# Two attention layers, one spiking, with a routed expert feed-forward network

A Trainium2 kernel in raw Bass, and a series of changes to it. Each change is traced through the code, then its result is given.

The kernel runs an attention stage, then a middle stage of spiking causal attention and routing, then expert and result stages, over `B` = 8 batches of 1024 tokens and 128 channels. In the middle stage the tensor engine walks the list `STAGE`; each job in `IN_RING` fills one of `RING` = 6 PSUM banks and raises `s_fill`, and the vector or scalar engine named by `taker` empties it and raises `s_taken`, which `free_bank` awaits before the bank is filled again. Router logits and running expert counts pass through `ps_logit` and `ps_sum`, handed between engines by `s_logit`, `s_less`, `s_exp`, `s_chosen`, `s_sum` and `s_pos`. The GpSimd queue scatters 64 tiles of rows into `rows_in` at the indices in `pos`, counted on `s_sent`. The expert stage waits for the full count before it uses `rows_in`, and the result stage writes the output.

## The inputs

The reference program's inputs, by name, type and shape:

~~~text
x: float32 [8, 128, 32, 32]
L0_conv_w_proj: float32 [128, 384]
L0_conv_b_proj: float32 [384]
L0_conv_w_out: float32 [128, 128]
L0_conv_b_out: float32 [128]
L1_attn_Wq: float32 [128, 128]
L1_attn_Wk: float32 [128, 128]
L1_attn_Wv: float32 [128, 128]
L1_ffn_Wr: float32 [128, 8]
L1_ffn_br: float32 [8]
L1_ffn_W1: float32 [8, 128, 512]
L1_ffn_b1: float32 [8, 512]
L1_ffn_W2: float32 [8, 512, 128]
L1_ffn_b2: float32 [8, 128]
~~~

## The kernel

This version passes the check below. Parts that the changes do not touch are left out, as marked.

~~~python
import concourse.bass as bass
from concourse import mybir
from contextlib import ExitStack
F32 = mybir.dt.float32
BF16 = mybir.dt.bfloat16
I32 = mybir.dt.int32
U32 = mybir.dt.uint32
ALU = mybir.AluOpType
ACT = mybir.ActivationFunctionType
AX = mybir.AxisListType
B, C, N = 8, 128, 1024
HEADS, DH = 8, 16
G = 2
HG = HEADS // G
GROWS = HG * DH
P = 128
KT = N // P
HALF = N // 2
TILES = B * KT
QK_SCALE = DH ** -0.5
Q_THRESH, K_THRESH, V_THRESH, MASK_THRESH = 0.25, 0.25, 0.3, 0.1
LN_EPS = 1e-5
E, HID = 8, 512
HC = HID // P
PARTS = 3
RUN_A = (0, 0, 3)
RUNS_B = [(0, 1, 2), (0, 2, 1)]
A, BB = 0, 64
RUN_ROWS = DH * 3
MROWS = 2
STEPS = UNITS = B * G
QB = HG * KT // 2
STACK_BUFS, TWIN_BUFS = 3, 2
STACK_DMAS, TWIN_DMAS = 9, 6
LEAD_DMAS = 4
BLOCKS = 2 * KT
S_BANKS, M_BANKS = 4, 3
S_KINDS = ("score", "proj", "v", "bias", "back", "mturn", "out")
M_KINDS = ("max", "oturn")
PROBS = 4
COPY_AT = (KT, 0)
AHEAD_FIRST, AHEAD_MAX = 22, 26
OUTS = 4
ROUNDS = ((0, 4), (1, 5), (2, 0), (3, 1), (4, 2), (5, 3))
# ... lines 45 to 65 left out
def job_order():
    placed = []
    def put(at, kind, args):
        placed.append((at, len(placed), kind, args))
    m = AHEAD_FIRST
    for t in range(STEPS * BLOCKS):
        maxima = min(2, 2 * UNITS * QB - m)
        put(10 * t, "block", (t // BLOCKS, t % BLOCKS, m, maxima))
        put(10 * t + 12, "pv", (t // BLOCKS, t % BLOCKS))
# ... lines 75 to 111 left out
def filled_by(job):
    kind, args = job
    return [job] if kind in S_KINDS + M_KINDS else [use for use, _, last in halves(job) if last]
def begun_by(job):
    kind, args = job
    return [job] if kind in S_KINDS + M_KINDS else [use for use, _, last in halves(job) if use[0] == "max" or not last]
ORDER = job_order()
USES = [use for job in ORDER for use in begun_by(job)]
S_USE = {use: n for n, use in enumerate(u for u in USES if u[0] in S_KINDS)}
M_USE = {use: n for n, use in enumerate(u for u in USES if u[0] in M_KINDS)}
# ... lines 122 to 130 left out
FILL = fill_counts()
# ... lines 132 to 138 left out
def stack_dmas(u):
    return STACK_DMAS * (u // STACK_BUFS + 1) - (LEAD_DMAS if u % STACK_BUFS == 0 else 0)
def twin_dmas(u):
    return TWIN_DMAS * (u // TWIN_BUFS + 1) - (LEAD_DMAS if u % TWIN_BUFS == 0 else 0)
def proj_place(n):
    return 1 - n // 2, n % 2
def attention_kernel(nc, sb, psum, sem, x, w_proj, b_proj, w_out, b_out, t_all, mv, ident, identb, parts_dram,
# ... lines 146 to 154 left out
    b_sum = sb("b_sum", [P, 1], F32)
    full = [[sb(f"full{s}{h}", [P, HALF], F32) for h in range(2)] for s in range(2)]
    rest = sb("rest", [P, HALF], F32)
    parts = [sb(f"parts{s}", [P, PARTS, N], BF16) for s in range(2)]
    stack_q = [sb(f"stack_q{i}", [P, 2, HG, HALF], BF16) for i in range(STACK_BUFS)]
    stack_k = [sb(f"stack_k{i}", [P, HG, N], BF16) for i in range(STACK_BUFS)]
    twin_q = [sb(f"twin_q{i}", [RUN_ROWS, 2, HG, HALF], BF16) for i in range(TWIN_BUFS)]
    twin_k = [sb(f"twin_k{i}", [RUN_ROWS, HG, HALF], BF16) for i in range(TWIN_BUFS)]
    v_sb = [sb(f"v_sb{i}", [P, KT, HEADS, 32], F32) for i in range(2)]
    probs = sb("probs", [P, PROBS, HG, HALF], F32)
    neg_half = [sb(f"neg_half{i}", [P, 2, QB], F32) for i in range(2)]
    neg_max = [sb(f"neg_max{i}", [P, QB], F32) for i in range(2)]
    m_parts = [sb(f"m_parts{i}", [P, MROWS, QB], BF16) for i in range(2)]
    m_rows = [sb(f"m_rows{i}", [MROWS * QB, P], BF16) for i in range(2)]
    o_sb = sb("o_sb", [P, 2, HALF], F32)
    inv = [sb(f"inv{i}", [P, KT // 2, HG], F32) for i in range(2)]
    o_t = sb("o_t", [P, KT, C], F32)
    o_n = sb("o_n", [P, 2, HALF], F32)
    stats = sb("stats_a", [P, KT, 6], F32)
    scratch = sb("scratch", [P, 1], F32)
    ring = [psum(f"ring{i}", [P, HALF], F32) for i in range(S_BANKS)]
    slot = [psum(f"slot{i}", [P, HALF], F32) for i in range(M_BANKS)]
    acc = psum("acc", [P, HALF], F32)
    s_w = sem("s_w")
    s_b = [sem(f"s_b{i}") for i in range(2)]
# ... lines 180 to 210 left out
    N_CONST = 4
    PARTS_DMAS = 2 * G
    PUT_DMAS = (2, 3, 2)
    def wait_filled(eng, use):
        by, count = FILL[use]
        eng.wait_ge((s_fill if use[0] in S_KINDS else m_fill)[by], count)
    def wait_taken(eng, use):
        if use[0] in S_KINDS:
            n = S_USE[use]
            eng.wait_ge(s_empty[n % S_BANKS], n // S_BANKS + 1)
        else:
            n = M_USE[use]
            eng.wait_ge(m_empty[n % M_BANKS], n // M_BANKS + 1)
    def block_parts(n):
        s, half = proj_place(n)
        cols = slice(half * HALF, (half + 1) * HALF)
        return full[s][half], [parts[s][:, c if s == 0 else PARTS - 1 - c, cols] for c in range(PARTS)]
    RUNS_AT_A = [(A, *RUN_A)]
    RUNS_AT_B = [(BB, *RUNS_B[0]), (BB + 2 * DH, *RUNS_B[1])]
    RUNS_TWIN = [(0, *RUNS_B[0]), (2 * DH, *RUNS_B[1])]
    def load_q(eng, dst, b, g, runs, halves, done):
        for row, cq, _, n in runs:
            for half in halves:
                eng.dma_start(dst[row:row + n * DH, half, :, :],
                              parts_dram[b % 2, 0, g, cq:cq + n].rearrange("c (d h) n -> (c d) h n", d=DH)
                              [:, :, half * HALF:(half + 1) * HALF]).then_inc(done, 16)
    def load_k(eng, dst, b, g, runs, done, keys=N):
        for row, _, ck, n in runs:
            eng.dma_start(dst[row:row + n * DH, :, :],
                          parts_dram[b % 2, 1, g, ck:ck + n].rearrange("c (d h) n -> (c d) h n", d=DH)
                          [:, :, 0:keys]).then_inc(done, 16)
    with nc.Block() as block:
        @block.sync
        def _(sp):
            def put(b, s, g, c0, n, cols, done):
                sp.dma_start(parts_dram[b % 2, s, g, c0:c0 + n].rearrange("c r n -> r c n")[:, :, cols],
                             parts[s][g * GROWS:(g + 1) * GROWS, c0:c0 + n, cols]).then_inc(done, 16)
# ... lines 248 to 261 left out
            def load_twin(u):
                i, b, g = u % TWIN_BUFS, u // G, u % G
                if u >= TWIN_BUFS:
                    wait_filled(sp, ("max", (2 * QB * (u - TWIN_BUFS + 1) - 1, 0)))
                load_k(sp, twin_k[i], b, g, RUNS_TWIN, s_twin[i], HALF)
                load_q(sp, twin_q[i], b, g, RUNS_TWIN, (0, 1), s_twin[i])
            def put_max_rows(q):
# ... lines 269 to 287 left out
            put(0, 1, 0, 1, 2, slice(0, N), s_put[0])
            put(0, 0, 0, 0, 2, slice(0, HALF), s_put[0])
            sp.wait_ge(s_put[0], 16 * PUT_DMAS[0])
            load_k(sp, stack_k[0], 0, 0, RUNS_AT_B, s_lead)
            load_k(sp, twin_k[0], 0, 0, RUNS_TWIN, s_lead, HALF)
            sp.wait_ge(s_early, 8)
            put(0, 0, 0, 0, 2, slice(HALF, N), s_put[1])
            sp.wait_ge(s_split, 4)
            put(0, 1, 0, 0, 1, slice(0, N), s_put[1])
# ... lines 297 to 338 left out
            def ones_rows(i):
                pool.memset(stack_k[i][32:64, :, :], 1.0).then_inc(s_ones, 1)
# ... lines 341 to 397 left out
        def _(pe):
            def free_bank(use):
                if use[0] in S_KINDS:
                    n = S_USE[use]
                    if n >= S_BANKS:
                        pe.wait_ge(s_empty[n % S_BANKS], n // S_BANKS)
                    return ring[n % S_BANKS]
                n = M_USE[use]
                if n >= M_BANKS:
                    pe.wait_ge(m_empty[n % M_BANKS], n // M_BANKS)
                return slot[n % M_BANKS]
# ... lines 409 to 415 left out
            def maximum(out, m, half):
# ... lines 417 to 419 left out
                if half:
                    rows = slice(BB, BB + RUN_ROWS)
                    return pe.matmul(out[:, :], stack_q[u % STACK_BUFS][rows, qhalf, h, cols],
                                     stack_k[u % STACK_BUFS][rows, h, HALF:N], start=True, stop=True)
                return pe.matmul(out[:, :], twin_q[u % TWIN_BUFS][:, qhalf, h, cols],
                                 twin_k[u % TWIN_BUFS][:, h, :], start=True, stop=True)
            def score(out, s, i, base, start):
                j, h = i // HG, i % HG
                half, kt = j // KT, j % KT
                rows = slice(base, base + RUN_ROWS + (MROWS if base == A else 0))
                return pe.matmul(out[:, :], stack_k[s % STACK_BUFS][rows, h, kt * P:(kt + 1) * P],
                                 stack_q[s % STACK_BUFS][rows, half, h, :], start=start, stop=not start)
# ... lines 432 to 471 left out
            for job in ORDER:
# ... lines 473 to 492 left out
                elif kind == "proj":
# ... lines 494 to 497 left out
                    if b == 0:
                        pe.wait_ge(s_perm, 1 if s else 2)
                    pe.matmul(out[:, :], w_qk[s][:, :], xp[b % 2][:, half * HALF:(half + 1) * HALF],
                              start=True, stop=True).then_inc(s_fill[0], 1)
                elif kind == "v":
                    b, half = args
                    w_v = w_all[:, :].rearrange("c (h t d) -> c h t d", t=3, d=DH)[:, :, 2, :]
                    for k in range(KT // 2):
                        tok = half * HALF + k * P
                        mm = pe.matmul(out[:, k * P:(k + 1) * P].rearrange("p (h d) -> p h d", d=DH),
                                       xp[b % 2][:, tok:tok + P], w_v, start=True, stop=True)
# ... lines 509 to 524 left out
                elif kind == "out":
# ... lines 526 to 529 left out
                    for q in range(2):
                        tok = (2 * k + q) * P
                        dst = out[:, q * C:(q + 1) * C]
                        pe.matmul(dst, o_n[:, k // 2, tok % HALF:tok % HALF + P], w_o[:, :], start=True, stop=False)
                        mm = pe.matmul(dst, xr[:, tok:tok + P], ident[:, :], start=False, stop=True)
                    mm.then_inc(s_fill[0], 1)
        @block.scalar
        def _(act):
            def copy_out(s, half):
                act.wait_ge(s_pv, s * BLOCKS + (half + 1) * KT)
                if s:
                    wait_filled(act, ("oturn", (s - 1, half)))
                act.activation(o_sb[:, half, :], acc[:, :], ACT.Copy).then_inc(s_osb, 1)
# ... lines 543 to 625 left out
        def _(dve):
# ... lines 627 to 635 left out
            def least(q):
                for use in last_maxima(q):
                    wait_taken(dve, use)
                dve.tensor_tensor(neg_max[q % 2][:, :], neg_half[q % 2][:, 0, :], neg_half[q % 2][:, 1, :],
                                  ALU.min).then_inc(s_least, 1)
            dve.wait_ge(s_b[0], 16 * G)
            dve.tensor_scalar(b_q[:, :], b_qk[0][:, :], QK_SCALE, None, ALU.mult).then_inc(s_bq, 1)
# ... lines 643 to 653 left out
                kind, args = job
                if kind in ("block", "solo"):
                    for use in filled_by(job):
                        if use[0] == "max":
                            maximum(use)
                            q = use[1][0] // QB
                            if use == last_maxima(q)[-1]:
                                least(q)
                elif kind == "oturn":
                    s, half = args
                    b, g = s // G, s % G
                    use, n = job, M_USE[job]
                    heads = slot[n % M_BANKS][:, :].rearrange("p (k h d) -> p k h d", h=HG, d=32)
                    if b and g == 0:
                        wait_filled(dve, ("back", (b - 1, half)))
                    wait_filled(dve, use)
                    dve.reciprocal(inv[half][:, :, :], heads[:, :, :, DH]).then_inc(s_inv, 1)
                    dve.wait_ge(s_inv, 2 * s + half + 1)
                    dve.tensor_tensor(o_t[:, half * (KT // 2):(half + 1) * (KT // 2), g * GROWS:(g + 1) * GROWS]
                                      .rearrange("p k (h d) -> p k h d", d=DH), heads[:, :, :, 0:DH],
                                      inv[half][:, :, :].unsqueeze(3).broadcast_to([P, KT // 2, HG, DH]),
                                      ALU.mult).then_inc(m_empty[n % M_BANKS], 1)
                elif kind == "stats":
                    b, k = args
                    wait_taken(dve, ("out", (b, k)))
                    if b:
                        dve.wait_ge(s_aggr, OUTS * (b - 1) + k + 1)
                    for t in range(2 * k, 2 * k + 2):
                        last = dve.bn_stats(stats[:, t, :], t_all[:, b * KT + t, :])
                    last.then_inc(s_stat, 1)
                elif kind == "aggr":
                    b, k = args
                    dve.wait_ge(s_stat, OUTS * b + k + 1)
                    for t in range(2 * k, 2 * k + 2):
                        last = dve.bn_aggr(mv[:, b * KT + t, :], stats[:, t, :])
                    last.then_inc(s_aggr, 1)
def tile_of(ap, n):
    return ap[:, bass.ds(n, 1), :].rearrange("p a s -> p (a s)")
RING = 6
MASKS = [(m, lo, min(lo + HALF, N)) for m in range(KT) for lo in range((m + 1) * P, N, HALF)]
SCORES = [("mask", i) for i in range(4)] + [("diag", 0)] + [("mask", i) for i in range(4, 7)] + [("diag", 1)]
SCORES += [("mask", i) for i in range(7, len(MASKS))]
ROW = C + 1
REGION = (TILES + 1) * P
SLOTS = TILES + E - 1
FILLERS = E + SLOTS - TILES
def round_jobs(r):
    jobs = []
    spikes = []
    if r + 1 < B:
        spikes = [("spike", r + 1, (s, half)) for s in range(2) for half in range(2)]
        spikes += [("spike_v", r + 1, j) for j in range(2)]
    if 0 <= r < B:
        for i, (kind, n) in enumerate(SCORES):
            jobs.append((kind, r, n))
            if i % 2 and spikes:
                jobs.append(spikes.pop(0))
            if i == 5 and r >= 2:
                jobs.append(("sum", r - 2, None))
        jobs.append(("count", r, 0))
    jobs += spikes
    if r + 2 < B:
        jobs += [("turn", r + 2, j) for j in range(2)]
    if r == B:
        jobs.append(("sum", r - 2, None))
    if r >= 1:
        jobs += [("turn2", r - 1, j) for j in range(2)]
    if 0 <= r < B:
        jobs.append(("count", r, 1))
    if r >= 1:
        jobs.append(("logit", r - 1, None))
    if r == B:
        jobs.append(("sum", r - 1, None))
    return jobs
STAGE = [("turn", 0, j) for j in range(2)]
STAGE += [job for r in range(-1, B + 1) for job in round_jobs(r)]
IN_RING = [job for job in STAGE if job[0] not in ("logit", "sum")]
PLACE = {job: n for n, job in enumerate(IN_RING)}
def taker(job):
    return "dve" if job[0] in ("spike", "spike_v", "diag", "count") else "act"
def taken_counts():
    done, counts = {"act": 0, "dve": 0}, {}
# ... lines 736 to 739 left out
TAKEN = taken_counts()
def paces(r):
    jobs = [job for job in round_jobs(r) if job in PLACE]
    return [jobs[k * len(jobs) // KT] for k in range(KT)]
POOL_Z, DVE_Z2 = 4, 4
def scalar_z(b):
    return (KT - POOL_Z) * (b == 2) + (KT * (b - 1) - POOL_Z) * (b > 2)
def middle_stage(nc, sb, psum, sem, w_raw, s_raw, wr, br, t_all, z_all, mv, var1, rstd1, power, z,
                 ident, rows_in, tails, p_max, gain, slot_expert,
                  slot_start, slot_row, tail_row, s_sent, s_tail, s_table, load_weights):
    w_t = sb("w_t", [P, 3, C], F32)
    w_r = sb("w_r", [P, E], F32)
    b_r = sb("b_r", [1, KT, E], F32)
    one_row = sb("one_row", [1, P], F32)
    shift1 = sb("shift1", [P, TILES], F32)
    stats = sb("stats", [P, KT, 6], F32)
    mv2 = sb("mv2", [P, TILES, 2], F32)
    var2 = sb("var2", [P, TILES], F32)
    rstd2 = sb("rstd2", [P, TILES], F32)
    shift2 = sb("shift2", [P, TILES], F32)
    zt = [sb(f"zt{i}", [P, N], F32) for i in range(2)]
    zt2 = [sb(f"zt2_{i}", [P, N], F32) for i in range(2)]
    spikes = [[sb(f"spikes{i}{s}", [P, N], BF16) for s in range(2)] for i in range(2)]
    spikes_v = [sb(f"spikes_v{i}", [P, KT, C], BF16) for i in range(2)]
    diag = [sb(f"diag{i}", [P, KT, P], BF16) for i in range(2)]
    mask = [sb(f"mask{i}", [P, KT, N], BF16) for i in range(2)]
    causal = sb("causal", [P, P], BF16)
    before = sb("before", [P, P], BF16)
    ones = sb("ones", [P, P], BF16)
    rank = sb("rank", [P, E], F32)
    chosen = [sb(f"chosen{i}", [P, KT + 1, E], BF16) for i in range(2)]
    logit = sb("logit", [P, KT, E], F32)
    prob = sb("prob", [P, KT, E], F32)
    work = sb("work", [P, KT, E], F32)
    place = sb("place", [P, KT, E], F32)
    above = sb("above", [P, KT, E], F32)
    own = sb("own", [P, KT, E], F32)
    col = [sb(f"col{i}", [P, KT], F32) for i in range(5)]
    run = [sb(f"run{i}", [P, E], F32) for i in range(2)]
    pos = sb("pos", [P, TILES], U32)
    region = sb("region", [P, E], F32)
    n_e = sb("n_e", [P, E], I32)
    tiles_i = sb("tiles_i", [P, E], I32)
    tiles_e = sb("tiles_e", [P, E], F32)
    end_e = sb("end_e", [P, E], F32)
    gap_e = sb("gap_e", [P, E], F32)
    ones_e = sb("ones_e", [P, E], F32)
    slot_no = sb("slot_no", [P, SLOTS], F32)
    slot_f = sb("slot_f", [P, SLOTS], F32)
    past = sb("past", [P, SLOTS, E], F32)
    bank = [psum(f"bank{i}", [P, HALF], F32) for i in range(RING)]
    ps_logit = psum("ps_logit", [P, KT * E], F32)
    ps_sum = psum("ps_sum", [P, (KT + 1) * E], F32)
    s_w = sem("m_w")
    s_c = sem("m_c")
    s_cut = sem("m_cut")
    s_wt = sem("m_wt")
    s_wc = sem("m_wc")
    s_var1 = sem("m_var1")
    s_rstd1 = sem("m_rstd1")
    s_shift1 = sem("m_shift1")
    s_za = sem("m_za")
    s_zp = sem("m_zp")
    s_fill = sem("m_fill")
    s_taken = {"act": sem("m_act"), "dve": sem("m_dve")}
    s_stat = sem("m_stat")
    s_aggr = sem("m_aggr")
    s_var2 = sem("m_var2")
    s_rstd2 = sem("m_rstd2")
    s_shift2 = sem("m_shift2")
    s_z2d = sem("m_z2d")
    s_z2a = sem("m_z2a")
    s_logit = sem("m_logit")
    s_less = sem("m_less")
    s_exp = sem("m_exp")
    s_chosen = sem("m_chosen")
    s_sum = sem("m_sum")
    s_pos = sem("m_pos")
    s_v = sem("m_v")
    N_CONST = 11
    LAST = slice((B - 1) * KT, B * KT)
    def wait_filled(eng, job):
        eng.wait_ge(s_fill, PLACE[job] + 1)
    def wait_taken(eng, job):
        eng.wait_ge(s_taken[taker(job)], TAKEN[job])
    def bank_of(job):
        return bank[PLACE[job] % RING]
    def sync(sp):
        sp.dma_start(w_r[:, :], wr).then_inc(s_w, 16)
        sp.dma_start(b_r[:, :, :], br.unsqueeze(0).unsqueeze(0).broadcast_to([1, KT, E])).then_inc(s_w, 16)
        load_weights(sp)
# ... lines 831 to 833 left out
        for e in range(E):
            sp.wait_ge(s_pos, B + 1)
            row = sp.value_load(tail_row[0:1, e:e + 1], min_val=0, max_val=E * REGION - P)
            sp.dma_start(rows_in[bass.ds(row, P), :], tails[:, e, :]).then_inc(s_tail, 16)
    def gpsimd(pool):
        def fill(ap, value):
            pool.memset(ap, value).then_inc(s_c, 1)
        def count_up(ap, pattern, base, channel):
            pool.iota(ap, pattern, base=base, channel_multiplier=channel,
                      allow_small_or_imprecise_dtypes=True).then_inc(s_c, 1)
# ... lines 844 to 857 left out
        def scatter(b, k):
            t = b * KT + k
            if k == 0:
                pool.wait_ge(s_pos, b + 1)
                pool.wait_ge(s_z2d, (b + 1) * DVE_Z2)
                pool.wait_ge(s_z2a, (b + 1) * (KT - DVE_Z2))
            pool.indirect_dma_start(rows_in, bass.IndirectOffsetOnAxis(ap=pos[:, t:t + 1], axis=0),
                                    z_all[:, t, :], None).then_inc(s_sent, 16)
        def inverse_root(b):
            cols = slice(b * KT, (b + 1) * KT)
            pool.wait_ge(s_var2, b + 1)
            pool.tensor_tensor(rstd2[:, cols], var2[:, cols], power[:, cols], ALU.pow).then_inc(s_rstd2, 1)
# ... lines 870 to 879 left out
        count_up(z_all[:, :, C].bitcast(I32).rearrange("p (n q) -> p n q", q=KT), [[N, B], [1, KT]], 0, KT)
        pool.memset(tails[:, :, :], 0.0).then_inc(s_cut, 1)
        pool.wait_ge(s_cut, 3)
        pool.iota(tails[:, :, C].bitcast(I32), [[P, FILLERS]], base=B * N, channel_multiplier=1,
                  allow_small_or_imprecise_dtypes=True).then_inc(s_cut, 1)
        pool.wait_ge(s_c, N_CONST)
        for r in range(1, B):
            for k, job in enumerate(paces(r)):
                if k == 2:
                    inverse_root(r - 1)
                if k < 4 and r >= 3:
                    wait_filled(pool, job)
                    scatter(r - 3, k + 4)
                if k >= 4 and r >= 2:
                    wait_filled(pool, job)
                    scatter(r - 2, k - 4)
        wait_filled(pool, ("count", B - 1, 1))
        scatter(B - 3, 4)
        pool.wait_ge(s_chosen, B - 1)
        scatter(B - 3, 5)
        inverse_root(B - 1)
        scatter(B - 3, 6)
        scatter(B - 3, 7)
        wait_filled(pool, ("turn2", B - 1, 0))
        scatter(B - 2, 0)
        wait_filled(pool, ("turn2", B - 1, 1))
        scatter(B - 2, 1)
        wait_taken(pool, ("turn2", B - 1, 1))
        scatter(B - 2, 2)
        scatter(B - 2, 3)
        pool.wait_ge(s_logit, B)
        scatter(B - 2, 4)
        pool.wait_ge(s_exp, B)
        scatter(B - 2, 5)
        pool.wait_ge(s_chosen, B)
        scatter(B - 2, 6)
        scatter(B - 2, 7)
        for k in range(KT):
            scatter(B - 1, k)
    def tensor(pe):
        def weights():
            pe.wait_ge(s_raw, 48)
            for n in range(3):
                mm = pe.transpose(bank[RING - 1][:, n * C:(n + 1) * C], w_raw[:, n, :], ident[:, :])
            mm.then_inc(s_wt, 1)
            pe.wait_ge(s_wc, 1)
        def free_bank(job):
            n = PLACE[job]
            if n >= RING:
                wait_taken(pe, IN_RING[n - RING])
            return bank_of(job)
        def turn(job):
            _, b, j = job
            if b == 2 and j == 0:
                pe.wait_ge(s_zp, POOL_Z)
            elif b >= 2:
                pe.wait_ge(s_za, scalar_z(b) - 4 * (1 - j))
            out = free_bank(job)
            for q in range(4):
                mm = pe.transpose(out[:, q * P:(q + 1) * P], z[b % 2][:, j * 4 + q, :], ident[:, :])
            mm.then_inc(s_fill, 1)
        def turn2(job):
            _, b, j = job
            pe.wait_ge((s_z2d, s_z2a)[j], (b + 1) * 4)
            out = free_bank(job)
            for q in range(4):
                mm = pe.transpose(out[:, q * P:(q + 1) * P], z_all[:, b * KT + j * 4 + q, 0:C], ident[:, :])
            mm.then_inc(s_fill, 1)
        def spike(job):
            _, b, (s, half) = job
            wait_taken(pe, ("turn", b, half))
            out = free_bank(job)
            pe.matmul(out[:, :], w_t[:, s, :], zt[b % 2][:, half * HALF:(half + 1) * HALF],
                      start=True, stop=True).then_inc(s_fill, 1)
        def spike_v(job):
            _, b, j = job
            out = free_bank(job)
            for q in range(4):
                tok = j * 4 + q
                mm = pe.matmul(out[:, q * C:(q + 1) * C], zt[b % 2][:, tok * P:(tok + 1) * P], w_t[:, 2, :],
                               start=True, stop=True)
            mm.then_inc(s_fill, 1)
        def score(job):
            _, b, i = job
            m, lo, hi = MASKS[i]
            out = free_bank(job)
            pe.matmul(out[:, 0:hi - lo], spikes[b % 2][1][:, m * P:(m + 1) * P], spikes[b % 2][0][:, lo:hi],
                      start=True, stop=True).then_inc(s_fill, 1)
        def on_diagonal(job):
            _, b, j = job
            if j == 0:
                for s in range(2):
                    for half in range(2):
                        wait_taken(pe, ("spike", b, (s, half)))
            out = free_bank(job)
            for q in range(4):
                cols = slice((j * 4 + q) * P, (j * 4 + q + 1) * P)
                mm = pe.matmul(out[:, q * P:(q + 1) * P], spikes[b % 2][1][:, cols], spikes[b % 2][0][:, cols],
                               start=True, stop=True)
            mm.then_inc(s_fill, 1)
        def count(job):
            _, b, j = job
            wait_taken(pe, ("diag", b, j))
            wait_taken(pe, ("mask", b, (4, len(MASKS) - 1)[j]))
            wait_taken(pe, ("spike_v", b, j))
            out = free_bank(job)
            for q in range(4):
                l = j * 4 + q
                for m in range(l + 1):
                    keys = diag[b % 2][:, l, :] if m == l else mask[b % 2][:, m, l * P:(l + 1) * P]
                    mm = pe.matmul(out[:, q * C:(q + 1) * C], keys, spikes_v[b % 2][:, m, :],
                                   start=(m == 0), stop=(m == l))
            mm.then_inc(s_fill, 1)
        def logits(b):
            if b:
                pe.wait_ge(s_less, b)
            out = ps_logit
            pe.matmul(out[:, :], one_row[:, :], b_r[:, :, :].rearrange("o k e -> o (k e)"), start=True, stop=False)
            for j in range(2):
                wait_taken(pe, ("turn2", b, j))
            for k in range(KT):
                mm = pe.matmul(out[:, k * E:(k + 1) * E], zt2[b % 2][:, k * P:(k + 1) * P], w_r[:, :],
                               start=False, stop=(k == KT - 1))
            mm.then_inc(s_logit, 1)
        def sums(b):
            pe.wait_ge(s_chosen, b + 1)
            if b:
                pe.wait_ge(s_pos, b)
            flat = chosen[b % 2][:, :, :].rearrange("p t e -> p (t e)")
            out = ps_sum
            pe.matmul(out[:, :], before[:, :], flat, start=True, stop=False)
            for d in range(1, KT + 1):
                mm = pe.matmul(out[:, d * E:(KT + 1) * E], ones[:, :], flat[:, 0:(KT + 1 - d) * E],
                               start=False, stop=(d == KT))
            mm.then_inc(s_sum, 1)
        do = {"turn": turn, "turn2": turn2, "spike": spike, "spike_v": spike_v, "mask": score, "diag": on_diagonal, "count": count}
        for job in STAGE:
            kind, b, _ = job
            if kind == "logit":
                if b == 0:
                    pe.wait_ge(s_w, 32)
                    pe.wait_ge(s_c, 3)
                logits(b)
            elif kind == "sum":
                if b == 0:
                    pe.wait_ge(s_c, N_CONST)
                    pe.wait_ge(s_cut, 2)
                sums(b)
            else:
                do[kind](job)
                if job == ("turn", 0, 1):
                    weights()
    def scalar(act):
        def turned(job, to, last):
            _, b, j = job
            wait_filled(act, job)
            if b >= 2:
                last(b - 2)
            act.activation(to[b % 2][:, j * HALF:(j + 1) * HALF], bank_of(job)[:, :],
                           ACT.Copy).then_inc(s_taken["act"], 1)
        def masked(job):
            _, b, i = job
            m, lo, hi = MASKS[i]
            if b >= 2 and i == 0:
# ... lines 1044 to 1048 left out
        def z_of(b, k):
            t = b * KT + k
            act.activation(z[b % 2][:, k, :], t_all[:, t, :], ACT.Identity, bias=shift1[:, t:t + 1],
                           scale=rstd1[:, t:t + 1]).then_inc(s_za, 1)
        def z2_of(b):
            act.wait_ge(s_shift2, b + 1)
            for t in range(b * KT + DVE_Z2, (b + 1) * KT):
                act.activation(z_all[:, t, 0:C], t_all[:, t, :], ACT.Identity, bias=shift2[:, t:t + 1],
                               scale=rstd2[:, t:t + 1]).then_inc(s_z2a, 1)
        def exp(b):
            act.wait_ge(s_less, b + 1)
            act.activation(prob[:, :, :], logit[:, :, :], ACT.Exp).then_inc(s_exp, 1)
        def weights():
            act.wait_ge(s_wt, 1)
            act.activation(w_t[:, :, :], bank[RING - 1][:, 0:3 * C].rearrange("p (n c) -> p n c", n=3),
                           ACT.Copy).then_inc(s_wc, 1)
        for job in STAGE:
# ... lines 1066 to 1089 left out
    def vector(dve):
        steps = [0]
        def step(instruction, beside=lambda: None):
            steps[0] += 1
            instruction.then_inc(s_v, 1)
            beside()
            dve.wait_ge(s_v, steps[0])
        def over_e(column):
            return column.unsqueeze(2).broadcast_to([P, KT, E])
        def over_t(row):
            return row.unsqueeze(1).broadcast_to([P, KT, E])
        def taken(instruction):
            instruction.then_inc(s_taken["dve"], 1)
        def spiked(job):
# ... lines 1104 to 1107 left out
            wait_filled(dve, job)
            taken(dve.tensor_scalar(spikes[b % 2][s][:, half * HALF:(half + 1) * HALF], bank_of(job)[:, :],
                                    (Q_THRESH, K_THRESH)[s], None, ALU.is_ge))
        def spiked_v(job):
# ... lines 1112 to 1127 left out
        def counted(job):
            _, b, j = job
            tiles = t_all[:, b * KT + j * 4:b * KT + j * 4 + 4, :]
            wait_filled(dve, job)
            taken(dve.tensor_tensor(tiles, tiles, bank_of(job)[:, :].rearrange("p (q c) -> p q c", c=C), ALU.add))
# ... lines 1133 to 1157 left out
        def less_max(b):
            dve.wait_ge(s_logit, b + 1)
            seen = ps_logit[:, :].rearrange("p (t e) -> p t e", e=E)
            step(dve.tensor_reduce(col[0][:, :], seen, AX.X, ALU.max))
            dve.tensor_tensor(logit[:, :, :], seen, over_e(col[0][:, :]), ALU.subtract).then_inc(s_less, 1)
        def choose(b, beside=lambda k: None):
            dve.wait_ge(s_exp, b + 1)
# ... lines 1165 to 1184 left out
        def positions(b):
            dve.wait_ge(s_sum, b + 1)
            so_far = region if b == 0 else run[b % 2]
            seen = ps_sum[:, :].rearrange("p (t e) -> p t e", e=E)
            step(dve.tensor_tensor(above[:, :, :], seen[:, 0:KT, :], over_t(so_far[:, :]), ALU.add))
            step(dve.tensor_tensor(own[:, :, :], above[:, :, :], chosen[b % 2][:, 0:KT, :], ALU.mult))
            step(dve.tensor_tensor(run[(b + 1) % 2][:, :], seen[:, KT, :], so_far[:, :], ALU.add))
            step(dve.tensor_reduce(col[4][:, :], own[:, :, :], AX.X, ALU.add))
            dve.tensor_copy(pos[:, b * KT:(b + 1) * KT], col[4][:, :]).then_inc(s_pos, 1)
        def table():
            total = run[B % 2]
            dve.tensor_copy(tail_row[:, :], total[:, :]).then_inc(s_pos, 1)
            step(dve.tensor_tensor(n_e[:, :], total[:, :], region[:, :], ALU.subtract))
            step(dve.tensor_scalar(tiles_i[:, :], n_e[:, :], P - 1, None, ALU.add))
# ... lines 1199 to 1204 left out
            step(dve.tensor_reduce(slot_f[:, :], past[:, :, :], AX.X, ALU.add))
            dve.tensor_scalar(slot_expert[:, :], slot_f[:, :], float(E - 1), None, ALU.min)
            dve.tensor_scalar(slot_start[:, :], slot_f[:, :], float(E - 1), float(HID), ALU.min,
                              ALU.mult).then_inc(s_table, 1)
            step(dve.tensor_tensor(past[:, :, :], past[:, :, :], gap_e[:, :].unsqueeze(1).broadcast_to([P, SLOTS, E]),
# ... lines 1210 to 1221 left out
        for job in STAGE:
            kind, b, args = job
            if kind == "spike":
                spiked(job)
            elif kind == "spike_v":
# ... lines 1227 to 1250 left out
    def all_taken(eng):
        for name in ("act", "dve"):
            eng.wait_ge(s_taken[name], max(TAKEN[job] for job in IN_RING if taker(job) == name))
    return (sync, gpsimd, tensor, scalar, vector), bank, zt, zt2, all_taken
def expert_stage(nc, sb, sem, bank, zt2, all_taken, weights, s_ew, s_sent, s_tail, s_table, s_told, ident, slot_expert, slot_start,
# ... lines 1256 to 1258 left out
    X_RING, Y_RING = 8, 4
# ... lines 1260 to 1274 left out
    GROUP = 24
    def groups():
        return [(s, min(GROUP, SLOTS - s)) for s in range(0, SLOTS, GROUP)]
    def wait_told(eng, s):
        eng.wait_ge(s_told[s % Y_RING], 16 * (s // Y_RING + 1))
    def sync(sp):
        regs = [sp.alloc_register(f"row{k}") for k in range(GROUP)]
        sp.wait_ge(s_table, 2)
        for s0, n in groups():
            sp.load(regs[0:n], slot_row[0:1, s0:s0 + n])
            row = [sp.snap(regs[j], min_val=0, max_val=E * REGION + (FILLERS - E - 1) * P) for j in range(n)]
            if s0 == 0:
                sp.wait_ge(s_sent, 16 * TILES)
                sp.wait_ge(s_tail, 16 * (E + 1))
            for j in range(n):
# ... lines 1290 to 1301 left out
    def tensor(pe):
        regs = [pe.alloc_register(f"start{k}") for k in range(2)]
        def start_of(s):
            reg = regs[s % 2]
            pe.load([reg], slot_start[0:1, s:s + 1])
            return pe.snap(reg, min_val=0, max_val=(E - 1) * HID)
        def turn(s):
            pe.wait_ge(s_x[s % X_RING], 16 * (s // X_RING + 1))
            if s >= 2:
                pe.wait_ge(s_xt, s - 1)
            pe.transpose(ps_x[s % 2][:, 0:P], x_in[:, s % X_RING, 0:C], ident[:, :]).then_inc(s_turn, 1)
        def up(s):
            pe.wait_ge(s_w1, s + 1)
            pe.wait_ge(s_xt, s + 1)
            if s >= 2:
                pe.wait_ge(s_gelu, s - 1)
            for k in range(HC):
                mm = pe.matmul(ps_h[s % 2][:, k * P:(k + 1) * P], w1_of[:, s % 2, k * P:(k + 1) * P],
                               xt[:, s % 2, :], start=True, stop=True)
            mm.then_inc(s_up, 1)
        def down(s, start):
            pe.wait_ge(s_gelu, s + 1)
            if s >= 2:
                pe.wait_ge(s_y, s - 1)
            for k in range(HC):
                mm = pe.matmul(ps_y[s % 2][:, 0:C], hid_t[:, s % 2, k * P:(k + 1) * P],
                               w2_flat[:, bass.ds(start + k * C, C)], start=(k == 0), stop=(k == HC - 1))
            mm.then_inc(s_down, 1)
        pe.wait_ge(s_ew, 64)
        pe.wait_ge(s_table, 1)
        all_taken(pe)
        turn(0)
        up(0)
        turn(1)
        for s in range(SLOTS):
            if s + 1 < SLOTS:
                up(s + 1)
            if s + 2 < SLOTS:
                turn(s + 2)
            down(s, start_of(s))
# ... lines 1342 to 1352 left out
        def expert_of(s):
            reg = regs[s % 3]
            dve.load([reg], slot_expert[0:1, s:s + 1])
            return dve.snap(reg, min_val=0, max_val=E - 1)
# ... lines 1357 to 1362 left out
        def copy_xt(s):
            dve.wait_ge(s_turn, s + 1)
            dve.tensor_copy(xt[:, s % 2, :], ps_x[s % 2][:, 0:P]).then_inc(s_xt, 1)
        def result(s, e):
            dve.wait_ge(s_down, s + 1)
            if s >= Y_RING:
                wait_told(dve, s - Y_RING)
            dve.tensor_tensor(y[:, s % Y_RING, :], ps_y[s % 2][:, 0:C], tile_of(b2_sb, e), ALU.add).then_inc(s_y, 1)
# ... lines 1371 to 1381 left out
    def all_up(eng):
        eng.wait_ge(s_xt, SLOTS)
        eng.wait_ge(s_gelu, SLOTS)
    return (sync, gpsimd, tensor, scalar, vector), all_up
def result_stage(nc, sb, sem, bank, zt, all_up, z_all, t_all, gain, ident, rows_tok, s_told, out):
    RINGS, Y_RING = 4, 4
    ps = bank[0:RINGS]
    LOADS = [(0, KT // 2), (KT // 2, KT // 2)] + [(b * KT, KT) for b in range(1, B)]
# ... lines 1390 to 1394 left out
    def turned(n):
        return zt[n % RINGS // 2][:, n % 2 * HALF:(n % 2 + 1) * HALF]
    def load(eng, n):
        t, count = LOADS[n]
# ... lines 1399 to 1402 left out
    def all_told(eng):
        for r in range(Y_RING):
            eng.wait_ge(s_told[r], 16 * len(range(r, SLOTS, Y_RING)))
# ... lines 1406 to 1411 left out
    def tensor(pe):
        all_up(pe)
        for n in range(2 * B):
            pe.wait_ge(s_add, 4 * (n + 1))
            if n >= RINGS:
                pe.wait_ge(s_oc, n - RINGS + 1)
            for q in range(4):
                mm = pe.transpose(ps[n % RINGS][:, q * P:(q + 1) * P], t_all[:, 4 * n + q, :], ident[:, :])
            mm.then_inc(s_ot, 1)
# ... lines 1421 to 1429 left out
    def sync(sp):
# ... lines 1431 to 1433 left out
        for n in range(2 * B):
            sp.wait_ge(s_oc, n + 1)
            sp.dma_start(out[n // 2, :, n % 2 * HALF:(n % 2 + 1) * HALF],
                         turned(n)).then_inc(s_out[n % RINGS], 16)
        for r in range(RINGS):
            sp.wait_ge(s_out[r], 16 * len(range(r, 2 * B, RINGS)))
    return sync, tensor, scalar, vector
def build(nc, x, w_proj, b_proj, w_out, b_out, wq, wk, wv, wr, br, w1, b1, w2, b2, out):
    rows_in = nc.dram_tensor("rows_in", [E * REGION + (FILLERS - E) * P, ROW], F32).ap()
    rows_tok = nc.dram_tensor("rows_tok", [B * N + FILLERS * P, C], F32).ap()
    parts_dram = nc.dram_tensor("parts_dram", [2, 2, G, 3, GROWS, N], BF16).ap()
    def allocators(ctx):
        return (lambda n, s, d: ctx.enter_context(nc.sbuf_tensor(n, s, d)),
                lambda n, s, d: ctx.enter_context(nc.psum_tensor(n, s, d)),
                lambda n: ctx.enter_context(nc.semaphore(n)))
    with ExitStack() as top:
# ... lines 1450 to 1462 left out
        def load_raw(sp):
            for n, w in enumerate((wq, wk, wv)):
                sp.dma_start(w_raw[:, n, :], w).then_inc(s_raw, 16)
# ... lines 1466 to 1490 left out
        s_ew = sem("e_w")
        s_sent = sem("e_sent")
        s_tail = sem("e_tail")
        s_table = sem("e_table")
# ... lines 1495 to 1501 left out
        with ExitStack() as ctx:
            sb, psum, sem = allocators(ctx)
            middle, bank, zt, zt2, all_taken = middle_stage(nc, sb, psum, sem, w_raw, s_raw, wr, br, t_all, z_all, mv_a,
                                                   var1, rstd1, power, z, ident,
                                                   rows_in, tails, p_max, gain, slot_expert, slot_start, slot_row, tail_row,
                                                   s_sent, s_tail, s_table, load_weights)
            expert, all_up = expert_stage(nc, sb, sem, bank, zt2, all_taken, (w1_sb, b1_sb, w2_sb, b2_sb), s_ew, s_sent, s_tail,
                                          s_table, s_told, ident, slot_expert, slot_start, slot_row, rows_in, rows_tok)
            result = result_stage(nc, sb, sem, bank, zt, all_up, z_all, t_all, gain, ident, rows_tok, s_told, out)
            with nc.Block() as block:
                @block.sync
                def _(sp):
                    middle[0](sp)
                    expert[0](sp)
                    result[0](sp)
                @block.gpsimd
                def _(pool):
                    middle[1](pool)
                    expert[1](pool)
                @block.tensor
                def _(pe):
                    middle[2](pe)
                    expert[2](pe)
                    result[1](pe)
                @block.scalar
                def _(act):
                    middle[3](act)
                    expert[3](act)
                    result[2](act)
                @block.vector
                def _(dve):
                    middle[4](dve)
                    expert[4](dve)
                    result[3](dve)
_INS = ['x', 'L0_conv_w_proj', 'L0_conv_b_proj', 'L0_conv_w_out', 'L0_conv_b_out', 'L1_attn_Wq', 'L1_attn_Wk',
        'L1_attn_Wv', 'L1_ffn_Wr', 'L1_ffn_br', 'L1_ffn_W1', 'L1_ffn_b1', 'L1_ffn_W2', 'L1_ffn_b2']
def kernel(**inputs):
# ... lines 1539 to 1543 left out
    for name in _INS:
# ... lines 1545 to 1548 left out
        args.append(nc.dram_tensor(f"in_{name}", a.shape, mybir.dt.from_np(a.dtype), kind="ExternalInput").ap())
    args.append(nc.dram_tensor("out_0", (B, C, N), F32, kind="ExternalOutput").ap())
# ... lines 1551 to 1554 left out
~~~

## The check

Each version is built for the chip and then run in the instruction-level simulator with its race detector on. The run must end, and the outputs must be finite and agree with the reference within bounds. A version can fail by a data race (a PSUM bank conflict among them), a semaphore race, a deadlock, NaN or inf, wrong values, a read of memory that it has not written, or a refusal by the build. The simulator fills memory that was never written with NaN and refuses most reads of bytes that still belong to an earlier tile.

## Change 1, to the kernel above

~~~diff
--- before.py
+++ after.py
@@ -788,8 +788,9 @@
     slot_f = sb("slot_f", [P, SLOTS], F32)
     past = sb("past", [P, SLOTS, E], F32)
     bank = [psum(f"bank{i}", [P, HALF], F32) for i in range(RING)]
-    ps_logit = psum("ps_logit", [P, KT * E], F32)
-    ps_sum = psum("ps_sum", [P, (KT + 1) * E], F32)
+    ps_small = psum("ps_small", [P, HALF], F32)
+    ps_logit = ps_small[:, 0:KT * E]
+    ps_sum = ps_small[:, KT * E:(2 * KT + 1) * E]
     s_w = sem("m_w")
     s_c = sem("m_c")
     s_cut = sem("m_cut")
@@ -962,6 +963,10 @@
         def score(job):
             _, b, i = job
             m, lo, hi = MASKS[i]
+            if i == 0:
+                for s in range(2):
+                    for half in range(2):
+                        wait_taken(pe, ("spike", b, (s, half)))
             out = free_bank(job)
             pe.matmul(out[:, 0:hi - lo], spikes[b % 2][1][:, m * P:(m + 1) * P], spikes[b % 2][0][:, lo:hi],
                       start=True, stop=True).then_inc(s_fill, 1)
~~~

The change places `ps_logit` and `ps_sum` in one PSUM tensor, `ps_small`, and makes the first mask score of each round wait for four `spike` jobs. Two things are to be checked: whether `logits` and `sums` never write `ps_small` while `positions` or `less_max` reads it, and whether each `start=True` clears no written-bits that an unfinished group in the other region needs.

`ps_logit` takes columns 0:64 of `ps_small` and `ps_sum` takes columns 64:136, so the regions share no byte. Columns 0:64 are written by `logits(b)` and read by `less_max(b)`; `pe.wait_ge(s_less, b)` holds `logits(b)` until `less_max(b - 1)` has made its last read. Columns 64:136 are written by `sums(b)` and read by `positions(b)`; `pe.wait_ge(s_pos, b)` holds `sums(b)` until `positions(b - 1)` is done. No write meets a read of the same bytes.

Each group is nine matmuls issued in one call, one with `start=True` and eight with `start=False`. The Trainium skill's page on PSUM says the first clears written-bits, not data, over the whole 2 KiB bank, and that matmuls complete in program order. `STAGE` alternates logit 0, sum 0, logit 1, sum 1, so a clear reaches the other region only after its ninth matmul. No unfinished group loses a bit, and finished data stay readable.

The four jobs that `score` awaits stand ahead of mask 0 in `STAGE`.

Verdict: it passes the check.

Result: the version passed the check.

## Change 2, on top of change 1

This one passes the check and is taken as given; a later change starts from it.

~~~diff
--- before.py
+++ after.py
@@ -963,10 +963,6 @@
         def score(job):
             _, b, i = job
             m, lo, hi = MASKS[i]
-            if i == 0:
-                for s in range(2):
-                    for half in range(2):
-                        wait_taken(pe, ("spike", b, (s, half)))
             out = free_bank(job)
             pe.matmul(out[:, 0:hi - lo], spikes[b % 2][1][:, m * P:(m + 1) * P], spikes[b % 2][0][:, lo:hi],
                       start=True, stop=True).then_inc(s_fill, 1)
@@ -998,6 +994,8 @@
         def logits(b):
             if b:
                 pe.wait_ge(s_less, b)
+            if b >= 2:
+                pe.wait_ge(s_pos, b - 1)
             out = ps_logit
             pe.matmul(out[:, :], one_row[:, :], b_r[:, :, :].rearrange("o k e -> o (k e)"), start=True, stop=False)
             for j in range(2):
~~~

## Change 3, to the kernel above

~~~diff
--- before.py
+++ after.py
@@ -915,6 +915,8 @@
         scatter(B - 2, 6)
         scatter(B - 2, 7)
         for k in range(KT):
+            if k in (0, 3, 6):
+                pool.wait_ge(s_sent, 16 * ((B - 1) * KT + k - 1))
             scatter(B - 1, k)
     def tensor(pe):
         def weights():
~~~

The change makes the GpSimd queue wait on `s_sent` before three of the last batch's scatters, each time for one scatter fewer than have been issued. Two things are to be checked: whether each awaited value is reachable from scatters already issued, and whether a wait on `s_sent` with a further scatter in flight is well defined under the increments of 16.

Ahead of the last loop the queue has issued 56 scatters: 20 and 24 in the loop over `r`, four more of batch 5 and eight of batch 6. Each raises `s_sent` by 16. At `k` = 0 the wait asks for 16 * 55 = 880 with 56 issued, which will bring 896. At `k` = 3 it asks for 928 of 944, and at `k` = 6 for 976 of 992. Every value is reached by scatters already issued, so none of the waits blocks for good.

All scatters share the one semaphore, and none earlier on this queue awaits `s_sent`, so many can be in flight at `k` = 0. The Trainium skill's page on DMA says the sixteen engines each post +1 as they finish, and that a later transfer's increments can fill an earlier one's count. With 896 coming, 880 names no particular set of 55 finished scatters: the sixteen missing increments may belong to several scatters.

The wait is thus a semaphore race, met first at `k` = 0. No printed line relies on the scatters that these waits name, since the expert stage waits at `sp.wait_ge(s_sent, 16 * TILES)` before it uses `rows_in`.

Verdict: it fails with a semaphore race.

Result: the version failed with a semaphore race.

~~~text
SemaphoreRace: Pool (I-16613) waits for semaphore $152 e_sent >= 880, which can be met by Pool (I-16364) (incremented it to 16), Pool (I-16368) (incremented it to 32), Pool (I-16372) (incremented it to 48), Pool (I-16376) (incremented it to 64), Pool (I-16380) (incremented it to 80), Pool (I-16384) (incremented it to 96), Pool (I-16390) (incremented it to 112), Pool (I-16394) (incremented it to 128), Pool (I-16401) (incremented it to 144), Pool (I-16405) (incremented it to 160), Pool (I-16409) (incremented it to 176), Pool (I-16413) (incremented it to 192), Pool (I-16417) (incremented it to 208), Pool (I-16421) (incremented it to 224), Pool (I-16427) (incremented it to 240), Pool (I-16431) (incremented it to 256), Pool (I-16438) (incremented it to 272), Pool (I-16442) (incremented it to 288), Pool (I-16446) (incremented it to 304), Pool (I-16450) (incremented it to 320), Pool (I-16454) (incremented it to 336), Pool (I-16458) (incremented it to 352), Pool (I-16464) (incremented it to 368), Pool (I-16468) (incremented it to 384), Pool (I-16475) (incremented it to 400), Pool (I-16479) (incremented it to 416), Pool (I-16483) (incremented it to 432), Pool (I-16487) (incremented it to 448), Pool (I-16491) (incremented it to 464), Pool (I-16495) (incremented it to 480), Pool (I-16501) ( [cut]
~~~

## Change 4, on top of change 1

This one passes the check and is taken as given; a later change starts from it.

~~~diff
--- before.py
+++ after.py
@@ -689,7 +689,7 @@
                     last.then_inc(s_aggr, 1)
 def tile_of(ap, n):
     return ap[:, bass.ds(n, 1), :].rearrange("p a s -> p (a s)")
-RING = 6
+RING = 7
 MASKS = [(m, lo, min(lo + HALF, N)) for m in range(KT) for lo in range((m + 1) * P, N, HALF)]
 SCORES = [("mask", i) for i in range(4)] + [("diag", 0)] + [("mask", i) for i in range(4, 7)] + [("diag", 1)]
 SCORES += [("mask", i) for i in range(7, len(MASKS))]
@@ -916,6 +916,8 @@
         scatter(B - 2, 6)
         scatter(B - 2, 7)
         for k in range(KT):
+            if k % 4 == 0:
+                pool.wait_ge(s_sent, 16 * ((B - 1) * KT + k))
             scatter(B - 1, k)
     def tensor(pe):
         def weights():
@@ -998,6 +1000,7 @@
         def logits(b):
             if b:
                 pe.wait_ge(s_less, b)
+                pe.wait_ge(s_pos, b)
             out = ps_logit
             pe.matmul(out[:, :], one_row[:, :], b_r[:, :, :].rearrange("o k e -> o (k e)"), start=True, stop=False)
             for j in range(2):
~~~

## Change 5, on top of change 4

~~~diff
--- before.py
+++ after.py
@@ -916,8 +916,6 @@
         scatter(B - 2, 6)
         scatter(B - 2, 7)
         for k in range(KT):
-            if k % 4 == 0:
-                pool.wait_ge(s_sent, 16 * ((B - 1) * KT + k))
             scatter(B - 1, k)
     def tensor(pe):
         def weights():
~~~

The change removes the two `s_sent` waits among the last batch's scatters, so that all eight are issued without a pause for completions. Two things are to be checked: whether `s_pos`, `s_z2d` and `s_z2a` order each scatter after the writes of its `pos` and `z_all` data, and whether the later wait for `16 * TILES` covers every scatter before `rows_in` is read.

A scatter reads `pos[:, t:t + 1]` and `z_all[:, t, :]`. At `k == 0` it awaits `s_pos` of `b + 1` and `s_z2d` and `s_z2a` of `4 * (b + 1)`; for the last batch these are 8, 32 and 32. `positions(b)` raises `s_pos` on the `tensor_copy` that writes the batch's eight columns of `pos`. `z2_of` raises `s_z2a` once for each of its four tiles, and `s_z2d` carries `DVE_Z2` = 4 for the others. Column `C` is written by `count_up` ahead of `pool.wait_ge(s_c, N_CONST)`. Scatters 1 to 7 follow on the same queue. The removed waits counted finished scatters, which write neither `pos` nor `z_all`, so the sources remain ordered.

The queue issues 20 scatters for `k + 4` and 24 for `k - 4` in the loop over `r`, then four of batch 5, eight of batch 6 and eight of batch 7: 64 in all. At 16 each that is 1024, equal to `16 * TILES`. `sp.wait_ge(s_sent, 16 * TILES)` is the complete total, so it passes only when every scatter has landed.

Verdict: it passes the check.

Result: the version passed the check.

## Change 6, on top of change 2

~~~diff
--- before.py
+++ after.py
@@ -994,8 +994,6 @@
         def logits(b):
             if b:
                 pe.wait_ge(s_less, b)
-            if b >= 2:
-                pe.wait_ge(s_pos, b - 1)
             out = ps_logit
             pe.matmul(out[:, :], one_row[:, :], b_r[:, :, :].rearrange("o k e -> o (k e)"), start=True, stop=False)
             for j in range(2):
~~~

The change removes from `logits` the wait for `s_pos` to reach `b - 1`, leaving the `s_less` wait. Two things are to be checked: whether the tensor queue's remaining waits supply every ordering against `positions` that the removed wait gave, and whether `logits(b)` writes `ps_small` only when no vector read of `ps_sum` or `ps_logit` is in progress.

The removed line asked `logits(b)` for `s_pos` of `b - 1`, the end of `positions(b - 2)`. `STAGE` puts sum `b - 1` ahead of logit `b`, in the same round, and `sums(b - 1)` itself runs `pe.wait_ge(s_pos, b)` with its own index, so it asks for `b - 1` too. For `b` = 2 both ask for 1, and for `b` = 7 both ask for 6. The counter only rises and both waits sit on the tensor queue, so the remaining one supplies all that the removed one gave.

`logits(b)` writes columns 0:64 of `ps_small`. Their reader is `less_max(b - 1)`, finished by `pe.wait_ge(s_less, b)`. `positions(b - 2)` is finished by the wait above. The Trainium skill's page on PSUM says the opening matmul clears written-bits and keeps the data; those reads are over before it and see the finished sums.

Verdict: it passes the check.

Result: the version passed the check.

## Change 7, to the kernel above

~~~diff
--- before.py
+++ after.py
@@ -962,6 +962,10 @@
         def score(job):
             _, b, i = job
             m, lo, hi = MASKS[i]
+            if i == 0:
+                for s in range(2):
+                    for half in range(2):
+                        wait_taken(pe, ("spike", b, (s, half)))
             out = free_bank(job)
             pe.matmul(out[:, 0:hi - lo], spikes[b % 2][1][:, m * P:(m + 1) * P], spikes[b % 2][0][:, lo:hi],
                       start=True, stop=True).then_inc(s_fill, 1)
~~~

The change makes the first mask score of each batch wait until the vector engine has taken all four `spike` jobs of that batch. Two things are to be checked: whether those jobs precede that score in `STAGE` and are taken without needing its result, and whether the `TAKEN` counts awaited on `s_taken["dve"]` match the order in which the vector engine increments it.

In `IN_RING` the four `spike` jobs of batch 0 have places 2 to 5, and `("mask", 0, 0)` has place 10. For later batches they stand in round `b - 1`, behind scores 1, 3, 5 and 7, and mask 0 opens round `b`. Each take awaits its own fill with `wait_filled(dve, job)`, already issued by the tensor queue. For `b` of 1 or more, `("count", b - 1, 1)` has already awaited `("diag", b - 1, 1)`, which is score 8, behind all four. For batch 0, `free_bank` awaits place 4 already; the added place 5 is the one mask 1 awaits for its bank. None of these takes reads mask 0's result, so no circle forms.

`taken` adds one to `s_taken["dve"]` per job, and the vector loop is `for job in STAGE:`. By `taker` the vector jobs are `spike`, `spike_v`, `diag` and `count`. Batch 0's spikes are jobs 1 to 4 and its `spike_v` 5 and 6; batch 1's spikes are 7, 8, 10 and 11, with `diag` at 9 and 12. The strict queue raises the semaphore in that order, so each count means the job is done.

Verdict: it passes the check.

Result: the version passed the check.
